# A change to a kernel

A Trainium2 kernel in raw Bass. Each change is traced through the code before it is run; then its result is given, and at the end why.

## The inputs

From the reference program:

~~~python
kernel_name = 'mk_xattn_seq_d2_seqx_r8_d2b663'
~~~

The reference program's inputs, by name, type and shape:

~~~text
x: float32 [32, 128, 128]
ctx_1024: float32 [32, 128, 128]
itok_BxS_0_255: int32 [32, 128]
mask_BxS2_if1: int32 [32, 128]
L0_xattn_Wq: float32 [128, 128]
L0_xattn_bq: float32 [128]
L0_xattn_Wk: float32 [128, 128]
L0_xattn_bk: float32 [128]
L0_xattn_Wv: float32 [128, 128]
L0_xattn_bv: float32 [128]
L0_xattn_Wo: float32 [128, 128]
L0_xattn_bo: float32 [128]
L0_xattn_ln_gamma: float32 [128]
L0_xattn_ln_beta: float32 [128]
L1_xattn_gamma_q: float32 [128]
L1_xattn_gamma_kv: float32 [128]
L1_xattn_Wq: float32 [128, 128]
L1_xattn_Wk: float32 [128, 128]
L1_xattn_Wv: float32 [128, 128]
L1_xattn_Wo: float32 [128, 128]
~~~

## The kernel

This version passes the check below. Parts that the changes do not touch are left out, as marked.

~~~python
from contextlib import ExitStack
import concourse.bass as bass
from concourse import mybir
ALU = mybir.AluOpType
ACT = mybir.ActivationFunctionType
AX = mybir.AxisListType
F32 = mybir.dt.float32
BF16 = mybir.dt.bfloat16
I32 = mybir.dt.int32
LN_EPS = 1e-5
RMS_EPS = 1.1920929e-07
DEN_EPS = 1e-6
MASKED = -1e9
GROUP = 4
UNROLL = 2 * GROUP
TERMS = 6
Q_RUNS = ((0, 3), (3, 2), (5, 1))
K_RUNS = ((0, 3), (3, 2), (5, 1))
class Step:
    def __init__(self, base, it=None):
        self.base, self.it = base, it
        self.s = base % GROUP
    def b(self, lag):
        return Count(self.base + lag, UNROLL, self.it)
    def g(self, lag):
        return Count(self.base // GROUP + lag, UNROLL // GROUP, self.it)
class Count:
    def __init__(self, first, stride, it):
        self.first, self.stride, self.it = first, stride, it
    def within(self, n):
        return 0 <= self.first < n
    def value(self, times=1, plus=0):
        v = self.first * times + plus
        if self.it is None:
            return max(v, 0)
        assert v > 0
        return v + self.it * (self.stride * times)
    def half(self):
        return Count(self.first // 2, self.stride // 2, self.it)
def xattn_kernel(nc, x, xT_in, ctx, cT_in, idx, mask, w_qk, w_rest, cols_in, rows_in, out):
    B, S, D = x.shape
    H = 16
    HD = D // H
    T = H // 2
    NG = B // GROUP
    GT = GROUP * S
    E_ROWS = TERMS * HD
    MASK_ROW = 2 * E_ROWS
    M_ROW = MASK_ROW + 1
    A_ROWS = MASK_ROW + 1
    B_ROWS = M_ROW + 2
    CH = 4
    SCALE = float(HD) ** -0.5
    FLOOR_SCALE = DEN_EPS * HD
    SETUP_OPS = 14
    P = 128
    assert S == P and D == P and NG >= 8 and NG % 2 == 0
    es = ExitStack()
    with es:
        def sb(name, shape, dt=F32):
            return es.enter_context(nc.sbuf_tensor(name, shape, dt))
        def sem(name):
            return es.enter_context(nc.semaphore(name))
        def sems(name, n):
            return [sem(f"{name}{i}") for i in range(n)]
        q_scr = [nc.dram_tensor(f"q_scr{i}", [TERMS, D, GT], BF16).ap() for i in range(2)]
        k_scr = [nc.dram_tensor(f"k_scr{i}", [TERMS, D, GT], BF16).ap() for i in range(2)]
# ... lines 68 to 103 left out
        m_hi = sb("m_hi", [H, P], BF16)
        m_lo = sb("m_lo", [H, P], BF16)
        probs = [sb(f"probs{i}", [P, CH, 4 * P]) for i in range(2)]
        pvs = sb("pvs", [P, 2, P])
        rden = sb("rden", [P, T, 2])
        on = sb("on", [P, P])
        onT = sb("onT", [P, P])
        xb = [sb(f"xb{i}", [P, P]) for i in range(2)]
        y = sb("y", [P, P])
        bn = sb("bn", [P, 6])
# ... lines 114 to 116 left out
        rstd = sb("rstd", [P, 1])
        nmr = sb("nmr", [P, 1])
        zero = sb("zero", [P, 1])
        t1 = sb("t1", [P, P])
# ... lines 121 to 125 left out
        floor = sb("floor", [P, 1])
        x1T = sb("x1T", [P, P])
        q1 = sb("q1", [P, P])
        prodk = sb("prodk", [P, 3 * H, HD])
        s48 = sb("s48", [P, 3 * H])
        w48 = sb("w48", [P, 3, H])
        den = sb("den", [P, H])
        denm = sb("denm", [P, H])
        rec = sb("rec", [P, H])
        wn = sb("wn", [P, 3, H])
        prodv = sb("prodv", [P, 3, P])
        o1a = sb("o1a", [P, P])
        o1 = sb("o1", [P, P])
        o1T = sb("o1T", [P, P])
        def bank(name):
            return es.enter_context(nc.psum_tensor(name, [P, 512], F32))
        ps_a = [bank("ps_a0"), bank("ps_a1")]
        ps_b = [bank("ps_b0"), bank("ps_b1")]
        ps_tok = bank("ps_tok")
        ps_prep = bank("ps_prep")
        ps_l1 = bank("ps_l1")
# ... lines 147 to 161 left out
        a_ps, a_max, mT_ps, m_hi_ok, m_lo_ok, m_stacked = [sem(n) for n in ("a_ps", "a_max", "mT_ps", "m_hi_ok", "m_lo_ok", "m_stacked")]
        b_ps, exp_ok, pv_ps, pvs_ok = sem("b_ps"), sem("exp_ok"), sem("pv_ps"), sem("pvs_ok")
        tok_ps, rden_ok, on_ok, onT_ps, onT_ok, wo_ps = [sem(n) for n in ("tok_ps", "rden_ok", "on_ok", "onT_ps", "onT_ok", "wo_ps")]
        xb_ok, y_ok, bn_ok, mv_ok, ve_ok, nmu_ok, rstd_ok, nmr_ok, t1_ok, t2_ok, x1_ok = [sem(n) for n in (
            "xb_ok", "y_ok", "bn_ok", "mv_ok", "ve_ok", "nmu_ok", "rstd_ok", "nmr_ok", "t1_ok", "t2_ok", "x1_ok")]
        xssq_ok, floor_ok, o1a_ok = sem("xssq_ok"), sem("floor_ok"), sem("o1a_ok")
        x1T_ps, x1T_ok, q1_ps, q1_ok = sem("x1T_ps"), sem("x1T_ok"), sem("q1_ps"), sem("q1_ok")
        selk_ps, prodk_ok, s48_ok, w48_ok, den_ok, denm_ok, rec_ok, wn_ok = [sem(n) for n in (
            "selk_ps", "prodk_ok", "s48_ok", "w48_ok", "den_ok", "denm_ok", "rec_ok", "wn_ok")]
        selv_ps, prodv_ok, o1_ok, o1T_ps, o1T_ok, wo1_ps, out_ok = [sem(n) for n in (
            "selv_ps", "prodv_ok", "o1_ok", "o1T_ps", "o1T_ok", "wo1_ps", "out_ok")]
        out_stored = sems("out_stored", 2)
        FIRST, LOOP, LAST = -2 * GROUP, UNROLL, B + GROUP
        LOOPS = (B - 2 * GROUP - LOOP) // UNROLL
        def run(eng, step):
            for n in range(FIRST, LOOP):
                step(Step(n))
            with eng.Fori(0, LOOPS) as it:
                for s in range(UNROLL):
                    step(Step(LOOP + s, it))
            for n in range(LOOP + LOOPS * UNROLL, LAST):
                step(Step(n))
        def rows_of(tensor, g):
            at = g.value(GROUP)
            part = tensor[at:at + GROUP] if g.it is None else tensor[bass.ds(at, GROUP)]
            return part.rearrange("b s d -> s b d")
        def columns_of(tensor, g):
            at = g.value(GT)
            return tensor[:, at:at + GT] if g.it is None else tensor[:, bass.ds(at, GT)]
        def bcast_of(tensor, g):
            at = g.value(GT)
            flat = tensor.rearrange("(a b) s -> a (b s)", a=1)
            part = flat[:, at:at + GT] if g.it is None else flat[:, bass.ds(at, GT)]
            return part.to_broadcast([P, GT])
# ... lines 196 to 199 left out
            def write_scratch(scr, parts, runs, repeat, done):
                for i, (t0, n) in enumerate(runs):
                    src = parts[:, i:i + 1, :].to_broadcast([P, n, GT]) if repeat else parts[:, 0:n, :]
                    sp.dma_start(scr[t0:t0 + n].rearrange("t r n -> r t n"), src).then_inc(done, 16)
            def head_rows(scr, e):
                return scr[:, HD * T * e:HD * T * (e + 1), :].rearrange("t (d a) n -> t d (a n)", a=T)
            def load_group(g, p):
                sp.dma_start(xT[p][:, :], columns_of(xT_in, g)).then_inc(x_in[p], 16)
                sp.dma_start(cTk[p][:, :], columns_of(cT_in, g)).then_inc(ck_in[p], 16)
                sp.dma_start(maskb[p][:, :], bcast_of(mask, g)).then_inc(mask_in[p], 16)
            def load_context(g, p):
                sp.dma_start(cg[p][:, :, :], rows_of(ctx, g)).then_inc(c_in[p], 16)
# ... lines 212 to 285 left out
        def _(pool):
            setup = [0]
            def alone(ins):
                ins.then_inc(pool_setup, 1)
                setup[0] += 1
                pool.wait_ge(pool_setup, setup[0])
# ... lines 292 to 309 left out
            def power(dst, base, n, ok):
                return pool.tensor_tensor(dst, base, m_half[:, 0:n], ALU.pow).then_inc(ok, 1)
            def step(st):
# ... lines 313 to 322 left out
                if s == 2 and hot:
                    pool.wait_ge(idx_in[hot_g.first % 2], hot_g.half().value(16, 16))
                    pool.wait_ge(selv_ps, hot_g.value(GROUP, -GROUP))
                b = st.b(0)
                if b.within(B):
# ... lines 328 to 330 left out
                    if b.first == 0:
                        pool.wait_ge(c0_ok, 1)
                    pool.wait_ge(y_ok, b.value(plus=-1))
                    pool.tensor_tensor(xb[b.first % 2][:, :], xres[g.first % 2][:, s, :], c0[:, :], ALU.add).then_inc(xb_ok, 1)
                b = st.b(-3)
                if b.within(B):
                    pool.wait_ge(prodv_ok, b.value(plus=1))
                    pool.tensor_tensor(o1a[:, :], prodv[:, 0, :], prodv[:, 1, :], ALU.add).then_inc(o1a_ok, 1)
                    pool.wait_ge(o1a_ok, b.value(plus=1))
                    pool.wait_ge(o1T_ps, b.value())
                    pool.tensor_tensor(o1[:, :], o1a[:, :], prodv[:, 2, :], ALU.add).then_inc(o1_ok, 1)
                if hot:
                    p, j = hot_g.first % 2, (0 if s == 2 else 1)
                    hot_j = pool.tensor_scalar(onehot[p][:, j, :], idxb[p][:, :], pos[:, j:j + 1], None, ALU.is_equal)
                    if j == 1:
                        hot_j.then_inc(onehot_ok, 1)
                g = st.g(1)
                p = g.first % 2
                if s == 0 and g.within(NG):
                    pool.wait_ge(cssq_ok, g.value(GROUP, GROUP))
                    pool.tensor_tensor(cms[:, :], cssq[p][:, :], eps[:, 0:GROUP], ALU.add).then_inc(cms_ok, 1)
                    pool.wait_ge(cms_ok, g.value(plus=1))
                    pool.wait_ge(kv1_ok, g.value(GROUP, -GROUP))
                    power(crs[p][:, :], cms[:, :], GROUP, crs_ok)
                g = st.g(2)
                if s == 1 and g.within(NG):
                    pool.wait_ge(q_mid, g.value(plus=1))
                    pool.tensor_tensor(q3[:, 2, :], rq[:, :], q3[:, 1, :], ALU.subtract).then_inc(q_lo, 1)
                if s == 3 and g.within(NG):
                    pool.wait_ge(k_hi, g.value(plus=1))
# ... lines 361 to 363 left out
                if b.within(B):
                    pool.wait_ge(xssq_ok, b.value(plus=1))
                    pool.wait_ge(denm_ok, b.value())
                    pool.tensor_tensor(floor[:, :], xssq[:, :], eps[:, GROUP:GROUP + 1], ALU.add).then_inc(floor_ok, 1)
                b = st.b(-1)
                if b.within(B):
                    pool.wait_ge(mv_ok, b.value(plus=1))
                    pool.tensor_tensor(ve[:, :], mv[:, 1:2], eps[:, GROUP + 1:GROUP + 2], ALU.add).then_inc(ve_ok, 1)
                    pool.wait_ge(nmr_ok, b.value())
                    pool.tensor_tensor(nmu[:, :], zero[:, :], mv[:, 0:1], ALU.subtract).then_inc(nmu_ok, 1)
                    pool.wait_ge(ve_ok, b.value(plus=1))
                    pool.wait_ge(t1_ok, b.value())
                    power(rstd[:, :], ve[:, :], 1, rstd_ok)
                    pool.wait_ge(nmu_ok, b.value(plus=1))
                    pool.wait_ge(rstd_ok, b.value(plus=1))
                    pool.tensor_tensor(nmr[:, :], nmu[:, :], rstd[:, :], ALU.mult).then_inc(nmr_ok, 1)
                g = st.g(2)
# ... lines 381 to 385 left out
        def _(pe):
            pe.wait_ge(wqk_in, 16)
            def step(st):
                s = st.s
                cur, ahead, after = st.b(0), st.b(2), st.b(-1)
                def scores_kq(c):
                    if not cur.within(B):
                        return
                    p, at = (cur.first // GROUP) % 2, s * S
                    if c == 0:
                        pe.wait_ge(m_stacked, cur.value(32, 32))
                    pe.wait_ge(exp_ok, cur.value(4, c - 1))
                    for i in range(2):
                        t = 2 * c + i
                        last = nc.tensor.matmul(ps_b[c % 2][:, 2 * P * i:2 * P * (i + 1)],
                                                kst[p][0:B_ROWS, t, at:at + S],
                                                qst[p][0:B_ROWS, t, :, at:at + S], start=True, stop=True)
                    last.then_inc(b_ps, 1)
                def scores_qk(c):
                    if not ahead.within(B):
                        return
                    p, at = (ahead.first // GROUP) % 2, (ahead.first % GROUP) * S
                    if c == 0 and ahead.it is None and ahead.first == 0:
                        pe.wait_ge(ones_in, 16 * 4)
                        pe.wait_ge(pool_setup, SETUP_OPS)
                        pe.wait_ge(wt_ok, 1)
                    if c == 0 and at == 0:
                        gh = st.g(1).half()
                        pe.wait_ge(q_stacked[p], gh.value(32, 32))
                        pe.wait_ge(k_stacked[p], gh.value(48, 48))
                    if c == 0:
                        pe.wait_ge(m_hi_ok, ahead.value())
                        pe.wait_ge(m_lo_ok, ahead.value())
                    else:
                        pe.wait_ge(a_max, ahead.value(4, 0 if c == 1 else c - 1))
                    for h in range(4 * c, 4 * c + 4):
                        t, e = h // 2, h % 2
                        last = nc.tensor.matmul(ps_a[c % 2][:, (h % 4) * P:(h % 4 + 1) * P],
                                                qst[p][0:A_ROWS, t, e, at:at + S],
                                                kst[p][0:A_ROWS, t, at:at + S], start=True, stop=True)
                    last.then_inc(a_ps, 1)
                def max_rows():
                    if ahead.within(B):
                        pe.wait_ge(a_max, ahead.value(4, 4))
                        nc.tensor.matmul(ps_a[0][0:H, 0:P], negmax[:, :], ident[:, :], start=True, stop=True).then_inc(mT_ps, 1)
                def values():
                    if not cur.within(B):
                        return
                    pe.wait_ge(v_ok, cur.value(plus=1))
                    if cur.it is None and cur.first == 0:
                        pe.wait_ge(c0_ok, 1)
                    pe.wait_ge(y_ok, cur.value())
                    for half in range(2):
                        pe.wait_ge(exp_ok, cur.value(4, 2 * half + 2))
                        for e in range(2):
                            for j in range(4):
                                h = 8 * half + 2 * j + e
                                last = nc.tensor.matmul(ps_tok[32 * j:32 * j + 32, P * half:P * (half + 1)],
                                                        vpad[cur.first % 2][:, h, :],
                                                        probs[cur.first % 2][:, h // 4, (h % 4) * P:(h % 4 + 1) * P],
                                                        start=(e == 0), stop=(e == 1))
                    last.then_inc(pv_ps, 1)
                def to_tokens():
                    if after.within(B):
                        pe.wait_ge(pvs_ok, after.value(plus=1))
                        for half in range(2):
                            last = nc.tensor.transpose(ps_tok[:, P * half:P * (half + 1)], pvs[:, half, :], ident[:, :])
                        last.then_inc(tok_ps, 1)
                def to_features():
                    if after.within(B):
                        pe.wait_ge(on_ok, after.value(plus=1))
                        nc.tensor.transpose(ps_tok[:, 0:P], on[:, :], ident[:, :]).then_inc(onT_ps, 1)
                def out_proj0():
                    if after.within(B):
                        pe.wait_ge(onT_ok, after.value(plus=1))
                        nc.tensor.matmul(ps_tok[:, 0:P], onT[:, :], woT, start=True, stop=True).then_inc(wo_ps, 1)
                def l1_transpose():
                    b = st.b(-2)
                    if b.within(B):
                        pe.wait_ge(x1_ok, b.value(plus=1))
                        pe.wait_ge(out_ok, b.value(plus=-1))
                        nc.tensor.transpose(ps_l1[:, 0:P], x1[b.first % 4][:, :], ident[:, :]).then_inc(x1T_ps, 1)
                def l1_query():
                    b = st.b(-2)
                    if b.within(B):
                        pe.wait_ge(x1T_ok, b.value(plus=1))
                        nc.tensor.matmul(ps_l1[:, 0:P], x1T[:, :], wq1T, start=True, stop=True).then_inc(q1_ps, 1)
                def select(which, done):
                    b = st.b(-2 - which)
                    if not b.within(B):
                        return
                    i = b.first % GROUP
                    if which == 0:
                        if i == 0:
                            pe.wait_ge(onehot_ok, st.g(0).value(plus=1))
                            pe.wait_ge(onehot2_ok, st.g(0).value(plus=1))
                        pe.wait_ge(prodv_ok, b.value())
                        pe.wait_ge(kv1_ok, b.value(plus=1))
                    else:
                        pe.wait_ge(prodk_ok, b.value(plus=1))
                    for j in range(3):
                        last = nc.tensor.matmul(ps_sel[:, P * j:P * (j + 1)],
                                                onehot[(b.first // GROUP) % 2][:, j, i * S:(i + 1) * S],
                                                kv1[b.first % 4][:, P * which:P * (which + 1)], start=True, stop=True)
                    last.then_inc(done, 1)
                def l1_out_transpose():
                    b = st.b(-3)
                    if b.within(B):
                        pe.wait_ge(o1_ok, b.value(plus=1))
                        if st.b(-2).within(B):
                            pe.wait_ge(q1_ok, st.b(-2).value(plus=1))
                        else:
                            pe.wait_ge(out_ok, b.value())
                        nc.tensor.transpose(ps_l1[:, 0:P], o1[:, :], ident[:, :]).then_inc(o1T_ps, 1)
                def l1_out_proj():
                    b = st.b(-3)
                    if b.within(B):
                        pe.wait_ge(o1T_ok, b.value(plus=1))
                        nc.tensor.matmul(ps_l1[:, 0:P], o1T[:, :], wo1T, start=True, stop=True).then_inc(wo1_ps, 1)
                def project_ctx():
                    b = st.b(1)
                    if not b.within(B):
                        return
                    i, p = b.first % GROUP, (b.first // GROUP) % 2
                    gb = Step(st.base - 1, st.it).g(2)
                    if s == 1 and gb.within(NG):
                        pe.wait_ge(q_r, gb.value(plus=1))
                    elif s == 2 and gb.within(NG):
                        pe.wait_ge(k_f, gb.value(plus=1))
                    else:
                        pe.wait_ge(kv1_ok, b.value())
                    if i == 0:
                        gh = Count(b.first // GROUP, UNROLL // GROUP, b.it).half()
                        pe.wait_ge(cv_in[p], gh.value(16, 16))
                    nc.tensor.matmul(ps_prep[:, 0:3 * P], cTv[p][:, i * S:(i + 1) * S],
                                     wrest[:, 0:3, :], start=True, stop=True).then_inc(vkv_ps, 1)
                def group_piece():
                    g = st.g(2)
                    if s > 1 or not g.within(NG):
                        return
                    p = g.first % 2
                    if st.b(1).within(B):
                        pe.wait_ge(kv1_ok, st.b(1).value(plus=1))
                    early = st.it is None and st.base < 0
                    k_bank = ps_l1 if early else ps_prep
                    if s == 0:
                        pe.wait_ge(x_in[p], g.half().value(16, 16))
                        pe.wait_ge(q_r, g.value())
                        nc.tensor.matmul(ps_prep[:, :], wqk[:, 0, :], xT[p][:, :], start=True, stop=True).then_inc(q_ps, 1)
                    else:
                        pe.wait_ge(ck_in[p], g.half().value(16, 16))
                        pe.wait_ge(k_f, g.value())
                        nc.tensor.matmul(k_bank[:, :], wqk[:, 1, :], cTk[p][:, :], start=True, stop=True).then_inc(k_ps, 1)
                if st.it is None and st.base == -1:
                    pe.wait_ge(bv_ok, 1)
                    nc.tensor.matmul(ps_tok[:, 0:P], bv_rep[:, :], woT, start=True, stop=True).then_inc(c0_ps, 1)
                scores_kq(0)
                select(1, selv_ps)
                to_tokens()
                scores_qk(0)
                scores_kq(1)
                scores_qk(1)
                l1_transpose()
                scores_kq(2)
                to_features()
                select(0, selk_ps)
                scores_qk(2)
                l1_query()
                scores_kq(3)
                scores_qk(3)
                out_proj0()
                l1_out_transpose()
                project_ctx()
                l1_out_proj()
                values()
                max_rows()
                group_piece()
            run(pe, step)
        @block.scalar
        def _(act):
            with nc.allow_non_contiguous_dma("five numbers a partition, once"):
                act.dma_start(cols[:, :], cols_in).then_inc(vec_in, 16)
            act.wait_ge(vec_in, 16)
            act.activation(bv_rep[:, :], cols[:, 2:3].to_broadcast([P, P]), ACT.Copy).then_inc(bv_ok, 1)
            def scale_weights():
                act.wait_ge(wrest_in, 16)
                kv = wrest[:, 1:3, :].rearrange("p a n -> p (a n)")
                act.activation(kv, kv, ACT.Copy, scale=cols[:, 4:5])
                act.activation(wq1T, wq1T, ACT.Copy, scale=cols[:, 3:4]).then_inc(wt_ok, 1)
            def step(st):
# ... lines 576 to 578 left out
                def exps(c):
                    if cur.within(B):
                        act.wait_ge(b_ps, cur.value(4, c + 1))
                        if c == 0:
                            act.wait_ge(pv_ps, cur.value(plus=-1))
                        act.activation(probs[cur.first % 2][:, c, :], ps_b[c % 2][:, :], ACT.Exp, scale=SCALE).then_inc(exp_ok, 1)
                if st.it is None and st.base == FIRST + 3:
                    scale_weights()
                exps(0)
                exps(1)
                b = st.b(-2)
                if b.within(B):
                    act.wait_ge(x1T_ps, b.value(plus=1))
                    act.wait_ge(q1_ps, b.value())
                    act.activation(x1T[:, :], ps_l1[:, 0:P], ACT.Copy).then_inc(x1T_ok, 1)
                b = st.b(-1)
                if b.within(B):
                    act.wait_ge(onT_ps, b.value(plus=1))
                    act.wait_ge(wo_ps, b.value())
                    act.activation(onT[:, :], ps_tok[:, 0:P], ACT.Copy).then_inc(onT_ok, 1)
                exps(2)
                b = st.b(-2)
                if b.within(B):
                    act.wait_ge(x1_ok, b.value(plus=1))
                    act.wait_ge(floor_ok, b.value())
                    act.wait_ge(xssq_ok, b.value())
                    act.activation(sq_x[:, :], x1[b.first % 4][:, :], ACT.Square, scale=(FLOOR_SCALE / D) ** 0.5, accum_out=xssq[:, :]).then_inc(xssq_ok, 1)
                if s == 1 and g2.within(NG):
                    act.wait_ge(q_r, g2.value(plus=1))
                    act.activation(q3[:, 1, :], rq[:, :], ACT.Copy).then_inc(q_mid, 1)
                b = st.b(-2)
                if b.within(B):
                    act.wait_ge(q1_ps, b.value(plus=1))
                    act.wait_ge(prodk_ok, b.value())
                    act.activation(q1[:, :], ps_l1[:, 0:P], ACT.Copy).then_inc(q1_ok, 1)
                exps(3)
                if s == 3 and g2.within(NG):
                    act.wait_ge(k_r, g2.value(plus=1))
                    act.activation(k3[:, 1, :], rk[:, :], ACT.Copy).then_inc(k_mid, 1)
                if s == 2 and g2.within(NG):
                    act.wait_ge(k_f, g2.value(plus=1))
                    act.wait_ge(k_written, g2.value(48))
                    act.activation(k3[:, 0, :], kf[:, :], ACT.Copy).then_inc(k_hi, 1)
                b = st.b(-3)
                if b.within(B):
                    act.wait_ge(o1T_ps, b.value(plus=1))
                    act.wait_ge(wo1_ps, b.value())
                    act.activation(o1T[:, :], ps_l1[:, 0:P], ACT.Copy).then_inc(o1T_ok, 1)
                b = st.b(1)
                if b.within(B):
                    if b.it is None and b.first == 0:
                        act.wait_ge(vpad_ok, 1)
                    act.wait_ge(vkv_ps, b.value(plus=1))
                    act.wait_ge(pv_ps, b.value(plus=-1))
                    v = vpad[b.first % 2][:, :, :].rearrange("p (t e) c -> p t e c", e=2)
                    src = ps_prep[:, 0:P].rearrange("p (t e d) -> p t e d", e=2, d=HD)
                    act.activation(v[:, :, 0, 0:HD], src[:, :, 0, :], ACT.Copy)
                    act.activation(v[:, :, 1, HD:2 * HD], src[:, :, 1, :], ACT.Copy).then_inc(v_ok, 1)
                b = st.b(1)
                if b.within(B):
                    gb = Count(b.first // GROUP, UNROLL // GROUP, b.it)
                    act.wait_ge(crs_ok, gb.value(plus=1))
                    act.wait_ge(selv_ps, b.value(plus=-3))
                    act.activation(kv1[b.first % 4][:, :], ps_prep[:, P:3 * P], ACT.Copy,
                                   scale=crs[gb.first % 2][:, b.first % GROUP:b.first % GROUP + 1]).then_inc(kv1_ok, 1)
                b = st.b(2 * GROUP - 1)
                if b.within(B):
                    gb = Count(b.first // GROUP, UNROLL // GROUP, b.it)
                    p, i = gb.first % 2, b.first % GROUP
                    if i == 0:
                        act.wait_ge(c_in[p], gb.half().value(16, 16))
                        act.wait_ge(cms_ok, gb.value(plus=-1))
                    act.wait_ge(cssq_ok, b.value())
                    act.activation(sq_c[:, :], cg[p][:, i, :], ACT.Square, scale=float(D) ** -0.5, accum_out=cssq[p][:, i:i + 1]).then_inc(cssq_ok, 1)
                if cur.within(B):
                    act.wait_ge(pv_ps, cur.value(plus=1))
                    act.wait_ge(tok_ps, cur.value())
                    act.activation(pvs[:, :, :].rearrange("p a n -> p (a n)"), ps_tok[:, 0:2 * P], ACT.Copy).then_inc(pvs_ok, 1)
                b = st.b(2)
                if b.within(B):
                    act.wait_ge(mT_ps, b.value(plus=1))
                    act.wait_ge(m_stacked, b.value(32))
                    act.activation(m_hi[:, :], ps_a[0][0:H, 0:P], ACT.Copy).then_inc(m_hi_ok, 1)
                b = st.b(-1)
                if b.within(B):
                    act.wait_ge(rstd_ok, b.value(plus=1))
                    act.wait_ge(nmr_ok, b.value(plus=1))
                    act.wait_ge(t2_ok, b.value())
                    act.activation(t1[:, :], y[:, :], ACT.Identity, bias=nmr[:, :], scale=rstd[:, :]).then_inc(t1_ok, 1)
                if s == 0 and g2.within(NG):
                    act.wait_ge(q_ps, g2.value(plus=1))
                    act.wait_ge(q_written, g2.value(48))
                    act.activation(q3[:, 0, :], ps_prep[:, :], ACT.Identity, bias=cols[:, 0:1]).then_inc(q_hi, 1)
            run(act, step)
        @block.vector
        def _(dve):
            nc.vector.memset(qst[0][0:2 * E_ROWS, :, :, :].rearrange("p t e n -> p (t e n)").bitcast(F32), 0.0).then_inc(qst_zero, 1)
            dve.wait_ge(vec_in, 16)
            def step(st):
# ... lines 678 to 684 left out
                def maxima(c):
                    if ahead.within(B):
                        dve.wait_ge(a_ps, ahead.value(4, c + 1))
                        if c == 0:
                            dve.wait_ge(mT_ps, ahead.value())
                        nc.vector.tensor_reduce(negmax[:, 4 * c:4 * c + 4], ps_a[c % 2][:, :].rearrange("p (h k) -> p h k", h=4),
                                                AX.X, ALU.max, negate=True).then_inc(a_max, 1)
                def max_low():
                    if ahead.within(B):
                        dve.wait_ge(m_hi_ok, ahead.value(plus=1))
                        dve.wait_ge(m_stacked, ahead.value(32))
                        nc.vector.tensor_tensor(m_lo[:, :], ps_a[0][0:H, 0:P], m_hi[:, :], ALU.subtract).then_inc(m_lo_ok, 1)
                c = st.b(-3)
                if c.within(B):
                    dve.wait_ge(wn_ok, c.value(plus=1))
                    dve.wait_ge(selv_ps, c.value(plus=1))
                    dve.wait_ge(o1_ok, c.value())
                    nc.vector.tensor_tensor(prodv[:, :, :].rearrange("p j (h d) -> p (j h) d", d=HD),
                                            ps_sel[:, 0:3 * P].rearrange("p (c d) -> p c d", d=HD),
                                            wn[:, :, :].rearrange("p j h -> p (j h)")[:, :, None].to_broadcast([P, 3 * H, HD]),
                                            ALU.mult).then_inc(prodv_ok, 1)
                a = st.b(-1)
                if a.within(B):
                    pair = ps_tok[:, 0:2 * P].rearrange("p (t c) -> p t c", c=32)
                    dve.wait_ge(tok_ps, a.value(plus=1))
                    nc.vector.reciprocal(rden[:, :, :], pair[:, :, 16:32:HD]).then_inc(rden_ok, 1)
                    dve.wait_ge(rden_ok, a.value(plus=1))
                    dve.wait_ge(onT_ps, a.value())
                    nc.vector.tensor_tensor(on[:, :].rearrange("p (t e d) -> p t e d", e=2, d=HD),
                                            pair[:, :, 0:16].rearrange("p t (e d) -> p t e d", d=HD),
                                            rden[:, :, :, None].to_broadcast([P, T, 2, HD]), ALU.mult).then_inc(on_ok, 1)
                maxima(0)
                maxima(1)
                if s == 1 and g2.within(NG):
                    dve.wait_ge(q_hi, g2.value(plus=1))
                    dve.wait_ge(q_lo, g2.value())
                    nc.vector.scalar_tensor_tensor(out=rq[:, :], in0=ps_prep[:, :], scalar=cols[:, 0:1],
                                                   in1=q3[:, 0, :], op0=ALU.add, op1=ALU.subtract).then_inc(q_r, 1)
                if s == 2 and g2.within(NG):
                    dve.wait_ge(k_ps, g2.value(plus=1))
                    dve.wait_ge(keep_ok, g2.value(plus=1))
                    dve.wait_ge(k_r, g2.value())
                    k_bank = ps_l1 if st.it is None and st.base < 0 else ps_prep
                    nc.vector.scalar_tensor_tensor(out=kf[:, :], in0=k_bank[:, :], scalar=cols[:, 1:2],
                                                   in1=keep[:, :], op0=ALU.add, op1=ALU.mult).then_inc(k_f, 1)
                maxima(2)
                if s == 1 and g2.within(NG):
                    dve.wait_ge(mask_in[g2.first % 2], g2.half().value(16, 16))
                    nc.vector.tensor_scalar(keep[:, :], maskb[g2.first % 2][:, :], 0.0, None, ALU.not_equal).then_inc(keep_ok, 1)
                if s == 2 and g2.within(NG):
                    g1 = st.g(1)
                    if g1.first >= 0:
                        dve.wait_ge(k_stacked[g1.first % 2], g1.half().value(48, 48))
                    nc.vector.tensor_scalar(mrow[0:1, :], maskb[g2.first % 2][0:1, :], 0.0, MASKED / SCALE, ALU.is_equal, ALU.mult).then_inc(mrow_ok, 1)
                g = st.g(1)
                if s == 3 and g.within(NG):
                    if g.first == 0:
                        dve.wait_ge(pool_setup, SETUP_OPS)
                    dve.wait_ge(idx_in[g.first % 2], g.half().value(16, 16))
                    dve.wait_ge(selv_ps, g.value(GROUP, -GROUP))
                    nc.vector.tensor_scalar(onehot[g.first % 2][:, 2, :], idxb[g.first % 2][:, :], pos[:, 2:3], None, ALU.is_equal).then_inc(onehot2_ok, 1)
                maxima(3)
                if a.within(B):
                    dve.wait_ge(wo_ps, a.value(plus=1))
                    dve.wait_ge(xb_ok, a.value(plus=1))
                    dve.wait_ge(t1_ok, a.value())
                    nc.vector.tensor_tensor(y[:, :], ps_tok[:, 0:P], xb[a.first % 2][:, :], ALU.add).then_inc(y_ok, 1)
                if a.within(B):
                    dve.wait_ge(y_ok, a.value(plus=1))
                    nc.vector.bn_stats(bn[:, :], y[:, :]).then_inc(bn_ok, 1)
                    dve.wait_ge(bn_ok, a.value(plus=1))
                    dve.wait_ge(nmu_ok, a.value())
                b = st.b(-2)
                if b.within(B):
                    dve.wait_ge(selk_ps, b.value(plus=1))
                    dve.wait_ge(q1_ok, b.value(plus=1))
                    nc.vector.tensor_tensor(prodk[:, :, :].rearrange("p (j h) d -> p j (h d)", j=3),
                                            ps_sel[:, 0:3 * P].rearrange("p (j n) -> p j n", j=3),
                                            q1[:, None, :].to_broadcast([P, 3, P]), ALU.mult).then_inc(prodk_ok, 1)
                if a.within(B):
                    nc.vector.bn_aggr(mv[:, :], bn[:, :]).then_inc(mv_ok, 1)
                if b.within(B):
                    dve.wait_ge(prodk_ok, b.value(plus=1))
                    nc.vector.tensor_reduce(s48[:, :], prodk[:, :, :], AX.X, ALU.add).then_inc(s48_ok, 1)
                c = st.b(-3)
                if c.within(B):
                    gc = Count(c.first // GROUP, UNROLL // GROUP, c.it)
                    dve.wait_ge(wo1_ps, c.value(plus=1))
                    if c.first % GROUP == 0:
                        dve.wait_ge(out_stored[gc.first % 2], gc.half().value(16))
                    nc.vector.tensor_tensor(outg[gc.first % 2][:, c.first % GROUP, :], ps_l1[:, 0:P],
                                            x1[c.first % 4][:, :], ALU.add).then_inc(out_ok, 1)
                if b.within(B):
                    dve.wait_ge(s48_ok, b.value(plus=1))
                    nc.vector.scalar_tensor_tensor(out=w48[:, :, :].rearrange("p j h -> p (j h)"), in0=s48[:, :], scalar=0.0,
                                                   in1=s48[:, :], op0=ALU.max, op1=ALU.mult).then_inc(w48_ok, 1)
                    dve.wait_ge(w48_ok, b.value(plus=1))
                    nc.vector.tensor_reduce(den[:, :], w48[:, :, :].rearrange("p j h -> p h j"), AX.X, ALU.add).then_inc(den_ok, 1)
                if b.within(B):
                    dve.wait_ge(den_ok, b.value(plus=1))
                    dve.wait_ge(floor_ok, b.value(plus=1))
                    nc.vector.tensor_scalar(denm[:, :], den[:, :], floor[:, :], None, ALU.max).then_inc(denm_ok, 1)
                    dve.wait_ge(denm_ok, b.value(plus=1))
                    nc.vector.reciprocal(rec[:, :], denm[:, :]).then_inc(rec_ok, 1)
                    dve.wait_ge(rec_ok, b.value(plus=1))
                    nc.vector.tensor_tensor(wn[:, :, :], w48[:, :, :], rec[:, None, :].to_broadcast([P, 3, H]), ALU.mult).then_inc(wn_ok, 1)
                max_low()
            run(dve, step)
_WEIGHTS = ('L0_xattn_Wv', 'L1_xattn_Wk', 'L1_xattn_Wv', 'L0_xattn_Wo', 'L1_xattn_Wq', 'L1_xattn_Wo')
_COLS = ('L0_xattn_bv', 'L1_xattn_gamma_q', 'L1_xattn_gamma_kv')
_ROWS = ('L0_xattn_bo', 'L0_xattn_ln_gamma', 'L0_xattn_ln_beta')
def kernel(**inputs):
# ... lines 797 to 803 left out
    def heads(w):
        return w.reshape(8, 2, D // 16, -1).transpose(1, 2, 0, 3).reshape(D, -1)
# ... lines 806 to 819 left out
    for name, v in laid_out.items():
        v = _np.ascontiguousarray(v)
        arrays[f"in_{name}_dram"] = v
        args.append(nc.dram_tensor(f"in_{name}_dram", v.shape, _mybir.dt.from_np(v.dtype), kind="ExternalInput").ap())
    args.append(nc.dram_tensor("out_0_dram", shape, _mybir.dt.float32, kind="ExternalOutput").ap())
# ... lines 825 to 828 left out
~~~

## The check

Each version is built for the chip and then run in the instruction-level simulator with its race detector on. The run must end, and the outputs must be finite and agree with the reference within bounds. A version can fail by a data race, a semaphore race, a deadlock, NaN or inf, wrong values, a read of memory that it has not written, or a refusal by the build. The simulator fills memory that was never written with NaN and refuses most reads of bytes that still belong to an earlier tile. The race detector takes semaphore waits and drains, with what follows from them, as order. Queue order serves between TensorE's matmuls and transposes, except in the row-tile case below; on another engine it does not order a compute instruction's write after an earlier compute instruction's read, whatever the distance. It also counts as data races, when nothing orders them, two engines on one PSUM bank and 32-partition quadrant, reads included; two matmuls from different row tiles of one tiling mode into one bank and quadrant; and two Pool instructions in which different Q7 cores both read or both write the same 16 partitions, the cores being counted from each operand's start partition. A wait on an engine's compute instruction covers its earlier compute instructions. Most reads of SBUF or PSUM bytes last written under another tensor's name are refused, padding included.

## Change 1, to the kernel above

~~~diff
--- before.py
+++ after.py
@@ -332,13 +332,6 @@
                         pool.wait_ge(c0_ok, 1)
                     pool.wait_ge(y_ok, b.value(plus=-1))
                     pool.tensor_tensor(xb[b.first % 2][:, :], xres[g.first % 2][:, s, :], c0[:, :], ALU.add).then_inc(xb_ok, 1)
-                b = st.b(-3)
-                if b.within(B):
-                    pool.wait_ge(prodv_ok, b.value(plus=1))
-                    pool.tensor_tensor(o1a[:, :], prodv[:, 0, :], prodv[:, 1, :], ALU.add).then_inc(o1a_ok, 1)
-                    pool.wait_ge(o1a_ok, b.value(plus=1))
-                    pool.wait_ge(o1T_ps, b.value())
-                    pool.tensor_tensor(o1[:, :], o1a[:, :], prodv[:, 2, :], ALU.add).then_inc(o1_ok, 1)
                 if hot:
                     p, j = hot_g.first % 2, (0 if s == 2 else 1)
                     hot_j = pool.tensor_scalar(onehot[p][:, j, :], idxb[p][:, :], pos[:, j:j + 1], None, ALU.is_equal)
@@ -365,6 +358,13 @@
                     pool.wait_ge(xssq_ok, b.value(plus=1))
                     pool.wait_ge(denm_ok, b.value())
                     pool.tensor_tensor(floor[:, :], xssq[:, :], eps[:, GROUP:GROUP + 1], ALU.add).then_inc(floor_ok, 1)
+                b = st.b(-3)
+                if b.within(B):
+                    pool.wait_ge(prodv_ok, b.value(plus=1))
+                    pool.tensor_tensor(o1a[:, :], prodv[:, 0, :], prodv[:, 1, :], ALU.add).then_inc(o1a_ok, 1)
+                    pool.wait_ge(o1a_ok, b.value(plus=1))
+                    pool.wait_ge(o1T_ps, b.value())
+                    pool.tensor_tensor(o1[:, :], o1a[:, :], prodv[:, 2, :], ALU.add).then_inc(o1_ok, 1)
                 b = st.b(-1)
                 if b.within(B):
                     pool.wait_ge(mv_ok, b.value(plus=1))
@@ -540,24 +540,24 @@
                     pe.wait_ge(bv_ok, 1)
                     nc.tensor.matmul(ps_tok[:, 0:P], bv_rep[:, :], woT, start=True, stop=True).then_inc(c0_ps, 1)
                 scores_kq(0)
-                select(1, selv_ps)
                 to_tokens()
                 scores_qk(0)
                 scores_kq(1)
                 scores_qk(1)
+                select(1, selv_ps)
+                to_features()
                 l1_transpose()
                 scores_kq(2)
-                to_features()
-                select(0, selk_ps)
+                out_proj0()
                 scores_qk(2)
                 l1_query()
                 scores_kq(3)
+                select(0, selk_ps)
                 scores_qk(3)
-                out_proj0()
                 l1_out_transpose()
+                values()
                 project_ctx()
                 l1_out_proj()
-                values()
                 max_rows()
                 group_piece()
             run(pe, step)
@@ -586,16 +586,16 @@
                     scale_weights()
                 exps(0)
                 exps(1)
+                b = st.b(-1)
+                if b.within(B):
+                    act.wait_ge(onT_ps, b.value(plus=1))
+                    act.wait_ge(wo_ps, b.value())
+                    act.activation(onT[:, :], ps_tok[:, 0:P], ACT.Copy).then_inc(onT_ok, 1)
                 b = st.b(-2)
                 if b.within(B):
                     act.wait_ge(x1T_ps, b.value(plus=1))
                     act.wait_ge(q1_ps, b.value())
                     act.activation(x1T[:, :], ps_l1[:, 0:P], ACT.Copy).then_inc(x1T_ok, 1)
-                b = st.b(-1)
-                if b.within(B):
-                    act.wait_ge(onT_ps, b.value(plus=1))
-                    act.wait_ge(wo_ps, b.value())
-                    act.activation(onT[:, :], ps_tok[:, 0:P], ACT.Copy).then_inc(onT_ok, 1)
                 exps(2)
                 b = st.b(-2)
                 if b.within(B):
@@ -603,14 +603,14 @@
                     act.wait_ge(floor_ok, b.value())
                     act.wait_ge(xssq_ok, b.value())
                     act.activation(sq_x[:, :], x1[b.first % 4][:, :], ACT.Square, scale=(FLOOR_SCALE / D) ** 0.5, accum_out=xssq[:, :]).then_inc(xssq_ok, 1)
+                b = st.b(-2)
+                if b.within(B):
+                    act.wait_ge(q1_ps, b.value(plus=1))
+                    act.wait_ge(prodk_ok, b.value())
+                    act.activation(q1[:, :], ps_l1[:, 0:P], ACT.Copy).then_inc(q1_ok, 1)
                 if s == 1 and g2.within(NG):
                     act.wait_ge(q_r, g2.value(plus=1))
                     act.activation(q3[:, 1, :], rq[:, :], ACT.Copy).then_inc(q_mid, 1)
-                b = st.b(-2)
-                if b.within(B):
-                    act.wait_ge(q1_ps, b.value(plus=1))
-                    act.wait_ge(prodk_ok, b.value())
-                    act.activation(q1[:, :], ps_l1[:, 0:P], ACT.Copy).then_inc(q1_ok, 1)
                 exps(3)
                 if s == 3 and g2.within(NG):
                     act.wait_ge(k_r, g2.value(plus=1))
@@ -624,6 +624,16 @@
                     act.wait_ge(o1T_ps, b.value(plus=1))
                     act.wait_ge(wo1_ps, b.value())
                     act.activation(o1T[:, :], ps_l1[:, 0:P], ACT.Copy).then_inc(o1T_ok, 1)
+                if cur.within(B):
+                    act.wait_ge(pv_ps, cur.value(plus=1))
+                    act.wait_ge(tok_ps, cur.value())
+                    act.activation(pvs[:, :, :].rearrange("p a n -> p (a n)"), ps_tok[:, 0:2 * P], ACT.Copy).then_inc(pvs_ok, 1)
+                b = st.b(-1)
+                if b.within(B):
+                    act.wait_ge(rstd_ok, b.value(plus=1))
+                    act.wait_ge(nmr_ok, b.value(plus=1))
+                    act.wait_ge(t2_ok, b.value())
+                    act.activation(t1[:, :], y[:, :], ACT.Identity, bias=nmr[:, :], scale=rstd[:, :]).then_inc(t1_ok, 1)
                 b = st.b(1)
                 if b.within(B):
                     if b.it is None and b.first == 0:
@@ -641,6 +651,11 @@
                     act.wait_ge(selv_ps, b.value(plus=-3))
                     act.activation(kv1[b.first % 4][:, :], ps_prep[:, P:3 * P], ACT.Copy,
                                    scale=crs[gb.first % 2][:, b.first % GROUP:b.first % GROUP + 1]).then_inc(kv1_ok, 1)
+                b = st.b(2)
+                if b.within(B):
+                    act.wait_ge(mT_ps, b.value(plus=1))
+                    act.wait_ge(m_stacked, b.value(32))
+                    act.activation(m_hi[:, :], ps_a[0][0:H, 0:P], ACT.Copy).then_inc(m_hi_ok, 1)
                 b = st.b(2 * GROUP - 1)
                 if b.within(B):
                     gb = Count(b.first // GROUP, UNROLL // GROUP, b.it)
@@ -650,21 +665,6 @@
                         act.wait_ge(cms_ok, gb.value(plus=-1))
                     act.wait_ge(cssq_ok, b.value())
                     act.activation(sq_c[:, :], cg[p][:, i, :], ACT.Square, scale=float(D) ** -0.5, accum_out=cssq[p][:, i:i + 1]).then_inc(cssq_ok, 1)
-                if cur.within(B):
-                    act.wait_ge(pv_ps, cur.value(plus=1))
-                    act.wait_ge(tok_ps, cur.value())
-                    act.activation(pvs[:, :, :].rearrange("p a n -> p (a n)"), ps_tok[:, 0:2 * P], ACT.Copy).then_inc(pvs_ok, 1)
-                b = st.b(2)
-                if b.within(B):
-                    act.wait_ge(mT_ps, b.value(plus=1))
-                    act.wait_ge(m_stacked, b.value(32))
-                    act.activation(m_hi[:, :], ps_a[0][0:H, 0:P], ACT.Copy).then_inc(m_hi_ok, 1)
-                b = st.b(-1)
-                if b.within(B):
-                    act.wait_ge(rstd_ok, b.value(plus=1))
-                    act.wait_ge(nmr_ok, b.value(plus=1))
-                    act.wait_ge(t2_ok, b.value())
-                    act.activation(t1[:, :], y[:, :], ACT.Identity, bias=nmr[:, :], scale=rstd[:, :]).then_inc(t1_ok, 1)
                 if s == 0 and g2.within(NG):
                     act.wait_ge(q_ps, g2.value(plus=1))
                     act.wait_ge(q_written, g2.value(48))
@@ -694,7 +694,36 @@
                         dve.wait_ge(m_hi_ok, ahead.value(plus=1))
                         dve.wait_ge(m_stacked, ahead.value(32))
                         nc.vector.tensor_tensor(m_lo[:, :], ps_a[0][0:H, 0:P], m_hi[:, :], ALU.subtract).then_inc(m_lo_ok, 1)
-                c = st.b(-3)
+                a, b, c = st.b(-1), st.b(-2), st.b(-3)
+                pair = ps_tok[:, 0:2 * P].rearrange("p (t c) -> p t c", c=32)
+                if c.within(B):
+                    dve.wait_ge(s48_ok, c.value(plus=1))
+                    nc.vector.scalar_tensor_tensor(out=w48[:, :, :].rearrange("p j h -> p (j h)"), in0=s48[:, :], scalar=0.0,
+                                                   in1=s48[:, :], op0=ALU.max, op1=ALU.mult).then_inc(w48_ok, 1)
+                maxima(0)
+                if c.within(B):
+                    dve.wait_ge(w48_ok, c.value(plus=1))
+                    nc.vector.tensor_reduce(den[:, :], w48[:, :, :].rearrange("p j h -> p h j"), AX.X, ALU.add).then_inc(den_ok, 1)
+                if a.within(B):
+                    dve.wait_ge(tok_ps, a.value(plus=1))
+                    nc.vector.reciprocal(rden[:, :, :], pair[:, :, 16:32:HD]).then_inc(rden_ok, 1)
+                if c.within(B):
+                    dve.wait_ge(den_ok, c.value(plus=1))
+                    dve.wait_ge(floor_ok, c.value(plus=1))
+                    nc.vector.tensor_scalar(denm[:, :], den[:, :], floor[:, :], None, ALU.max).then_inc(denm_ok, 1)
+                if a.within(B):
+                    dve.wait_ge(rden_ok, a.value(plus=1))
+                    dve.wait_ge(onT_ps, a.value())
+                    nc.vector.tensor_tensor(on[:, :].rearrange("p (t e d) -> p t e d", e=2, d=HD),
+                                            pair[:, :, 0:16].rearrange("p t (e d) -> p t e d", d=HD),
+                                            rden[:, :, :, None].to_broadcast([P, T, 2, HD]), ALU.mult).then_inc(on_ok, 1)
+                if c.within(B):
+                    dve.wait_ge(denm_ok, c.value(plus=1))
+                    nc.vector.reciprocal(rec[:, :], denm[:, :]).then_inc(rec_ok, 1)
+                maxima(1)
+                if c.within(B):
+                    dve.wait_ge(rec_ok, c.value(plus=1))
+                    nc.vector.tensor_tensor(wn[:, :, :], w48[:, :, :], rec[:, None, :].to_broadcast([P, 3, H]), ALU.mult).then_inc(wn_ok, 1)
                 if c.within(B):
                     dve.wait_ge(wn_ok, c.value(plus=1))
                     dve.wait_ge(selv_ps, c.value(plus=1))
@@ -703,18 +732,6 @@
                                             ps_sel[:, 0:3 * P].rearrange("p (c d) -> p c d", d=HD),
                                             wn[:, :, :].rearrange("p j h -> p (j h)")[:, :, None].to_broadcast([P, 3 * H, HD]),
                                             ALU.mult).then_inc(prodv_ok, 1)
-                a = st.b(-1)
-                if a.within(B):
-                    pair = ps_tok[:, 0:2 * P].rearrange("p (t c) -> p t c", c=32)
-                    dve.wait_ge(tok_ps, a.value(plus=1))
-                    nc.vector.reciprocal(rden[:, :, :], pair[:, :, 16:32:HD]).then_inc(rden_ok, 1)
-                    dve.wait_ge(rden_ok, a.value(plus=1))
-                    dve.wait_ge(onT_ps, a.value())
-                    nc.vector.tensor_tensor(on[:, :].rearrange("p (t e d) -> p t e d", e=2, d=HD),
-                                            pair[:, :, 0:16].rearrange("p t (e d) -> p t e d", d=HD),
-                                            rden[:, :, :, None].to_broadcast([P, T, 2, HD]), ALU.mult).then_inc(on_ok, 1)
-                maxima(0)
-                maxima(1)
                 if s == 1 and g2.within(NG):
                     dve.wait_ge(q_hi, g2.value(plus=1))
                     dve.wait_ge(q_lo, g2.value())
@@ -727,7 +744,15 @@
                     k_bank = ps_l1 if st.it is None and st.base < 0 else ps_prep
                     nc.vector.scalar_tensor_tensor(out=kf[:, :], in0=k_bank[:, :], scalar=cols[:, 1:2],
                                                    in1=keep[:, :], op0=ALU.add, op1=ALU.mult).then_inc(k_f, 1)
+                if a.within(B):
+                    dve.wait_ge(wo_ps, a.value(plus=1))
+                    dve.wait_ge(xb_ok, a.value(plus=1))
+                    dve.wait_ge(t1_ok, a.value())
+                    nc.vector.tensor_tensor(y[:, :], ps_tok[:, 0:P], xb[a.first % 2][:, :], ALU.add).then_inc(y_ok, 1)
                 maxima(2)
+                if a.within(B):
+                    dve.wait_ge(y_ok, a.value(plus=1))
+                    nc.vector.bn_stats(bn[:, :], y[:, :]).then_inc(bn_ok, 1)
                 if s == 1 and g2.within(NG):
                     dve.wait_ge(mask_in[g2.first % 2], g2.half().value(16, 16))
                     nc.vector.tensor_scalar(keep[:, :], maskb[g2.first % 2][:, :], 0.0, None, ALU.not_equal).then_inc(keep_ok, 1)
@@ -743,18 +768,9 @@
                     dve.wait_ge(idx_in[g.first % 2], g.half().value(16, 16))
                     dve.wait_ge(selv_ps, g.value(GROUP, -GROUP))
                     nc.vector.tensor_scalar(onehot[g.first % 2][:, 2, :], idxb[g.first % 2][:, :], pos[:, 2:3], None, ALU.is_equal).then_inc(onehot2_ok, 1)
-                maxima(3)
                 if a.within(B):
-                    dve.wait_ge(wo_ps, a.value(plus=1))
-                    dve.wait_ge(xb_ok, a.value(plus=1))
-                    dve.wait_ge(t1_ok, a.value())
-                    nc.vector.tensor_tensor(y[:, :], ps_tok[:, 0:P], xb[a.first % 2][:, :], ALU.add).then_inc(y_ok, 1)
-                if a.within(B):
-                    dve.wait_ge(y_ok, a.value(plus=1))
-                    nc.vector.bn_stats(bn[:, :], y[:, :]).then_inc(bn_ok, 1)
                     dve.wait_ge(bn_ok, a.value(plus=1))
                     dve.wait_ge(nmu_ok, a.value())
-                b = st.b(-2)
                 if b.within(B):
                     dve.wait_ge(selk_ps, b.value(plus=1))
                     dve.wait_ge(q1_ok, b.value(plus=1))
@@ -763,10 +779,10 @@
                                             q1[:, None, :].to_broadcast([P, 3, P]), ALU.mult).then_inc(prodk_ok, 1)
                 if a.within(B):
                     nc.vector.bn_aggr(mv[:, :], bn[:, :]).then_inc(mv_ok, 1)
+                maxima(3)
                 if b.within(B):
                     dve.wait_ge(prodk_ok, b.value(plus=1))
                     nc.vector.tensor_reduce(s48[:, :], prodk[:, :, :], AX.X, ALU.add).then_inc(s48_ok, 1)
-                c = st.b(-3)
                 if c.within(B):
                     gc = Count(c.first // GROUP, UNROLL // GROUP, c.it)
                     dve.wait_ge(wo1_ps, c.value(plus=1))
@@ -774,20 +790,6 @@
                         dve.wait_ge(out_stored[gc.first % 2], gc.half().value(16))
                     nc.vector.tensor_tensor(outg[gc.first % 2][:, c.first % GROUP, :], ps_l1[:, 0:P],
                                             x1[c.first % 4][:, :], ALU.add).then_inc(out_ok, 1)
-                if b.within(B):
-                    dve.wait_ge(s48_ok, b.value(plus=1))
-                    nc.vector.scalar_tensor_tensor(out=w48[:, :, :].rearrange("p j h -> p (j h)"), in0=s48[:, :], scalar=0.0,
-                                                   in1=s48[:, :], op0=ALU.max, op1=ALU.mult).then_inc(w48_ok, 1)
-                    dve.wait_ge(w48_ok, b.value(plus=1))
-                    nc.vector.tensor_reduce(den[:, :], w48[:, :, :].rearrange("p j h -> p h j"), AX.X, ALU.add).then_inc(den_ok, 1)
-                if b.within(B):
-                    dve.wait_ge(den_ok, b.value(plus=1))
-                    dve.wait_ge(floor_ok, b.value(plus=1))
-                    nc.vector.tensor_scalar(denm[:, :], den[:, :], floor[:, :], None, ALU.max).then_inc(denm_ok, 1)
-                    dve.wait_ge(denm_ok, b.value(plus=1))
-                    nc.vector.reciprocal(rec[:, :], denm[:, :]).then_inc(rec_ok, 1)
-                    dve.wait_ge(rec_ok, b.value(plus=1))
-                    nc.vector.tensor_tensor(wn[:, :, :], w48[:, :, :], rec[:, None, :].to_broadcast([P, 3, H]), ALU.mult).then_inc(wn_ok, 1)
                 max_low()
             run(dve, step)
 _WEIGHTS = ('L0_xattn_Wv', 'L1_xattn_Wk', 'L1_xattn_Wv', 'L0_xattn_Wo', 'L1_xattn_Wq', 'L1_xattn_Wo')
~~~

### Trace

1. The hunks in diff order.
   - Pool: `o1a`/`o1` of `st.b(-3)` move from before the `hot` block to after `floor` (`prodv_ok`, `o1a_ok`, `o1T_ps`, `o1_ok`).
   - PE: `select(1)` (`ps_sel`) moves after `scores_qk(1)`. `to_features` and `out_proj0` (`ps_tok`) move earlier, `select(0)` moves later, and `values` goes before `project_ctx`.
   - ACT: `onT` goes ahead of `x1T`, and `q1` ahead of `q_mid`. `pvs` and `t1` move to just after `o1T`. `m_hi` moves ahead of `cssq`.
   - DVE: the `w48`, `den`, `denm`, `rec`, `wn` chain moves from lag -2 at the end of a step to lag -3 at the start of the next, mixed with `maxima(0)`, `rden`, `on` and `maxima(1)`. `prodv` follows `wn`.
   - DVE: `y` goes ahead of `maxima(2)`, `bn_stats` follows it, and `maxima(3)` goes after `bn_aggr`.
   - No shape, buffer or semaphore is added.

2. Does the delayed DVE chain overwrite live bytes? Take step n.
   - `w48(n-3)` waits `s48_ok` n-2. The later `s48(n-2)` write follows the wait on `w48_ok`, so its source was already read.
   - The earlier reader of `w48` is `wn(n-4)`, and its `wn_ok` was awaited before `prodv(n-4)`.
   - `den`, `denm` and `rec` are each followed by a wait on their reader: `denm_ok`, `rec_ok`, `wn_ok`.
   - The reader of `wn` is `prodv(n-4)`. At step n-1 DVE waited `selk_ps` for block n-3, and PE issued that select only after `prodv_ok` n-3. The write is ordered.

3. `floor`: Pool waits `denm_ok` at `b.value()` before overwriting. The `b` assignment there is left out (partly left out: Pool, step). Lag -2 is consistent with the `xssq_ok` wait. At step n that asks for `denm(n-3)`, now early in DVE's step n. `denm(n-3)` in turn needs `floor(n-3)` from Pool's step n-1. No cycle from this pair.

4. `ps_tok`: `to_tokens`, `to_features`, `out_proj0` and `values` keep their relative order. `values` still has `pe.wait_ge(y_ok, cur.value())`, so `y(n-1)` has finished reading the bank. ACT's `pvs` waits `pv_ps`, and PE's `to_tokens` waits `pvs_ok`. One engine holds the bank at a time.

5. `ps_sel`: `select(1)` waits `prodk_ok` for n-3. `select(0)` waits `prodv_ok` at n-2, which covers `prodv(n-3)`. Both hold in the new order.

6. `bn` and `y` on DVE: the previous reader of `bn` is `bn_aggr(n-2)`. `y(n-1)` waits `t1_ok` n-1, which follows `rstd`, which follows `mv_ok`. So `bn_stats` writes after that read. `y` is overwritten after `bn_ok` and `t1_ok`. Clean.

7. PE against DVE for progress.
   - `on(n-1)` needs `to_tokens`, issued before `scores_qk(0)`.
   - `maxima(1)` needs `scores_qk(1)`, which precedes `select(1)`.
   - `prodv` needs `select(1)`, which depends on nothing from DVE after `maxima(0)`.
   - `y` needs `out_proj0`, now ahead of `scores_qk(2)`, while `maxima(2)` follows `y`.
   - `prodk` needs `select(0)`, which is ahead of `scores_qk(3)`.
   - These two queues agree with each other.

8. Pool's move: what waits does `o1` now stand behind? At s == 0 Pool meets
   `pool.wait_ge(cssq_ok, g.value(GROUP, GROUP))` with `g = st.g(1)`. At base 4, g.first is 2 and the awaited value is 2*4+4 = 12. In the old text `o1(1)` was issued before this line; in the new text it is issued after `cms`, `crs` and `floor`.

9. Who brings `cssq_ok` to 12? ACT increments it once a block, with `b = st.b(2 * GROUP - 1)`, i.e. lag 7. The guard `act.wait_ge(cssq_ok, b.value())` fits one increment per block. At base 4, b.first is 11, and finishing it makes the count 12. After step 3 the count is 11. So Pool's wait at step 4 can be met only by ACT's own step 4 instruction.

10. What stands before that instruction on ACT? In step 4 the `o1T` block at `b = st.b(-3)`, block 1, comes first: `act.wait_ge(o1T_ps, b.value(plus=1))`, which is `o1T_ps` >= 2. `cssq` comes after `o1T`, `pvs`, `t1`, `v`, `kv1` and `m_hi`. ACT's queue is strict FIFO in the Trainium skill's VectorE/ScalarE/GpSimdE queue statement in "PSUM — Partial Sum Buffer", so `cssq` cannot pass a blocked wait.

11. Who brings `o1T_ps` to 2? PE's `l1_out_transpose` at base 4 has b.first 1 and first does `pe.wait_ge(o1_ok, b.value(plus=1))`, that is `o1_ok` >= 2. The only increment of `o1_ok` in the printed code is Pool's `o1`. Step 3 gave block 0, count 1. Count 2 is Pool's step 4 `o1(1)`, which now sits behind the `cssq_ok` >= 12 wait.

12. The circle is closed:
   - Pool `cms` at step 4 needs ACT `cssq(11)`.
   - `cssq(11)` is behind ACT `o1T(1)`.
   - `o1T(1)` needs PE's transpose of `o1(1)`.
   - That transpose needs Pool `o1(1)`, which is behind `cms`.

   Could an omitted line break it? The lines omitted on ACT (576 to 578) sit at the head of its `step`, before `exps`, and the printed `cssq_ok` guard expects exactly b.first completions. Nothing in the diff alters either count.

13. Is the case reached? Step 4 is in the Python prologue `range(FIRST, LOOP)`, -8 to 7. NG >= 8, so group 2 and block 11 are within range. At step 0, `st.b(-3)` is -3 and `o1` is skipped, so `cms` for group 1 causes no circle. At steps 1 to 3 the `cms` wait is absent. Step 4 is the first meeting, and it does not depend on timing.

14. Old order as a contrast: `o1(1)` needed `prodv(1)` and preceded the `cssq_ok` wait, so ACT could pass `o1T` and reach `cssq(11)`. `floor` stood behind `cms` then too, but ACT's `sq_x` waits only the previous block's `floor`, so nothing ACT needed before `cssq` was held.

15. Weighing: the buffer and bank orders traced in steps 2 to 6 are covered by waits, and no race was found before step 4. The cyclic wait among Pool, ACT and PE is certain on every schedule, at the first s == 0 step that has an `o1` block. The forecast is a deadlock.

Verdict before the run: it deadlocks (chance of passing: 3 in 100).

### Result

The version deadlocked.

~~~text
DeadlockException: Deadlock detected!
simulate(): machine quiescent with 7 timeline(s) still parked — deadlock:
  Core 0: PE waits for PL, PL waits for ACT, ACT waits for PE.
  The program has branches, so an instruction said to be still to come may never run.
  Core 0: PE is stuck at I-1638 (EventSemaphore, just before kernel.py:499): o1_ok (Sem198) is 1 and must be >= 2. PL I-579 (TensorTensor, kernel.py:367) would add 1, but comes 7 instructions after I-568, where PL is stuck; 22 more instructions would add to it.
  Core 0: PL is stuck at I-568 (TensorTensor, kernel.py:344): cssq_ok (Sem146) is 11 and must be >= 12. ACT I-3726 (Activation, kernel.py:667) would add 1, but comes 13 instructions after I-3706, where ACT is stuck; 12 more instructions would add to it.
  Core 0: ACT is stuck at I-3706 (EventSemaphore, just before kernel.py:626): o1T_ps (Sem199) is 1 and must be >= 2. PE I-1639 (Matmult, kernel.py:499) would add 1, but comes 1 instruction after I-1638, where PE is stuck; 22 more instructions would add to it.
  Core 0: SP is stuck at I-170 (DMACopy, kernel.py:239): m_hi_ok (Sem157) is 6 and must be >= 7. ACT I-3724 (Activation, kernel.py:658) would add 1, but comes 12 instructions after I-3706, where ACT is stuck; 17 more instructions would add to it.
  Core 0: DVE is stuck at I-4989 (TensorTensor, kernel.py:791): wo1_ps (Sem201) is 1 and must be >= 2. PE I-1663 (Matmult, kernel.py:504) would add 1, but comes 20 instructions after I-1638, where PE is stuck; 22 more instructions would add to it.
~~~

## Trying a fix

Steps 8 to 12 found this: Pool lacks `cssq_ok` 12, PE `o1_ok` 2, ACT `o1T_ps` 2. Moved-up `t1` would close a second circle: its `rstd_ok` 4 also stands behind `cms`. Moving `cssq` ahead of `o1T` cures both; restoring Pool's `o1` cures only the first.

~~~diff
--- before.py
+++ after.py
@@ -620,4 +620,13 @@
                     act.wait_ge(k_written, g2.value(48))
                     act.activation(k3[:, 0, :], kf[:, :], ACT.Copy).then_inc(k_hi, 1)
+                b = st.b(2 * GROUP - 1)
+                if b.within(B):
+                    gb = Count(b.first // GROUP, UNROLL // GROUP, b.it)
+                    p, i = gb.first % 2, b.first % GROUP
+                    if i == 0:
+                        act.wait_ge(c_in[p], gb.half().value(16, 16))
+                        act.wait_ge(cms_ok, gb.value(plus=-1))
+                    act.wait_ge(cssq_ok, b.value())
+                    act.activation(sq_c[:, :], cg[p][:, i, :], ACT.Square, scale=float(D) ** -0.5, accum_out=cssq[p][:, i:i + 1]).then_inc(cssq_ok, 1)
                 b = st.b(-3)
                 if b.within(B):
@@ -657,13 +666,4 @@
                     act.wait_ge(m_stacked, b.value(32))
                     act.activation(m_hi[:, :], ps_a[0][0:H, 0:P], ACT.Copy).then_inc(m_hi_ok, 1)
-                b = st.b(2 * GROUP - 1)
-                if b.within(B):
-                    gb = Count(b.first // GROUP, UNROLL // GROUP, b.it)
-                    p, i = gb.first % 2, b.first % GROUP
-                    if i == 0:
-                        act.wait_ge(c_in[p], gb.half().value(16, 16))
-                        act.wait_ge(cms_ok, gb.value(plus=-1))
-                    act.wait_ge(cssq_ok, b.value())
-                    act.activation(sq_c[:, :], cg[p][:, i, :], ACT.Square, scale=float(D) ** -0.5, accum_out=cssq[p][:, i:i + 1]).then_inc(cssq_ok, 1)
                 if s == 0 and g2.within(NG):
                     act.wait_ge(q_ps, g2.value(plus=1))
~~~

At step 4, `cssq(11)` now needs neither `o1(1)` nor `rstd(3)`, so Pool passes `cms` and then supplies both. All waits of `cssq` travel with it, and its count and buffers stay the same. The remaining risks are the left-out SP order behind `c_in`, which `cssq` now awaits before `o1T`, and a race elsewhere in the reordered queues that the early deadlock hid. Both look less likely than a pass. Chance of passing: 85 in 100.

The patched version passed the check.

The pass confirms that the move ends the hang and that no race was hidden behind it in the simulator; the patched version was not run on a chip. It cures the fault, and every reordering of change 1 stays except that `cssq` again precedes `pvs`, `t1` and `m_hi`. The second circle, and what restoring `o1` alone would do, were reasoned and not run. Given up: `o1T`, `pvs`, `t1`, `v`, `kv1` and `m_hi` now queue behind `sq_c`. Pool's `cms` block, placed after `nmr`, is another place to mend, untested.

## Why change 1 failed

The deciding rule is in the code: in-order queues whose waits form a cycle never move. Before change 1, Pool issued `o1` ahead of the `cssq_ok` wait, which kept the first ring open. ACT issued `t1` after `sq_c`, which kept the second open: no instruction ahead of `sq_c` needed a result that Pool issues behind that wait. The Trainium skill's "Debugging Trainium Hangs" names unsatisfiable semaphore waits as a hang cause, so a chip would hang too.

The trace in hindsight. The deciding steps 8 to 12 hold, and the message confirms their counts. Step 3 leaned on a left-out assignment of `b`; nothing decisive rested on it. Step 12 stopped short of a second ring: ACT's moved `t1` also stands before `sq_c` and waits for `rstd_ok` and `nmr_ok` of block 3, which Pool raises behind the same wait. Restoring only the `o1` order would likely still hang there (not run). The patched version has neither ring. Its pass also supports the race checks of steps 2 to 6, as far as the detector goes.

To carry over. When blocks are reordered on several in-order queues, take each wait, first of all one that another engine meets only in the same step, here the group-wide `cssq_ok` one at `s == 0`, and check that nothing ahead of the awaited instruction needs a result now issued behind that wait.
